# Embedding taps moved to their own SBUF buffer with a denser packed load; start-up waits on the engines and the averaging matrix reworked

A Trainium2 kernel in raw Bass, reviewed for correctness before it was run.

## The reference

~~~python
import numpy as np
import jax
import jax.numpy as jnp
def _softmax(x, axis=-1):
    return jax.nn.softmax(x, axis=axis)
def _gelu(x):
    return jax.nn.gelu(x, approximate=True)
def _silu(x):
    return jax.nn.silu(x)
def _sigmoid(x):
    return jax.nn.sigmoid(x)
def _layernorm(x, axis=-1, eps=1e-05):
    m = jnp.mean(x, axis=axis, keepdims=True)
    v = jnp.var(x, axis=axis, keepdims=True)
    return (x - m) / jnp.sqrt(v + eps)
def _scatter_add(tgt, idx, src, axis=0):
    return tgt.at[idx].add(src)
def _segment_sum(src, seg, n):
    return jax.ops.segment_sum(src, seg, n)
kernel_name = 'mk_vit_tower_d1_tok_img256_r4_731083'
def setup_inputs(seed: int=0):
    np.random.seed(seed)
    _w = jnp.asarray
    def _rec_inputs():
        import jax
        import jax.numpy as jnp
        _rk = jax.random.key(seed)
        x = -0.0003702 + 0.999946 * jax.random.normal(jax.random.fold_in(_rk, 1), (64, 1, 224, 224), jnp.float32)
        return x
    x = _rec_inputs()
    def _L0_tok_setup():
        import jax, jax.numpy as jnp
        import numpy as np
        PH, PW = (64, 25)
        SH, SW = (64, 12)
        def _unfold(x, ph, pw, sh, sw):
            B, C, H, W = x.shape
            nh = (H - ph) // sh + 1
            nw = (W - pw) // sw + 1
            rows = jnp.arange(nh)[:, None] * sh + jnp.arange(ph)[None, :]
            cols = jnp.arange(nw)[:, None] * sw + jnp.arange(pw)[None, :]
            p = x[:, :, rows, :]
            p = p[:, :, :, :, cols]
            p = jnp.transpose(p, (0, 2, 4, 1, 3, 5))
            return p.reshape(B, nh * nw, C * ph * pw)
        key = jax.random.key(seed)
        kx, kw = jax.random.split(key, 2)
        x = jax.random.normal(kx, (64, 1, 64, 1000), dtype=jnp.float32)
        in_dim = 1 * PH * PW
        weight = jax.random.normal(kw, (in_dim, 64), dtype=jnp.float32) / np.sqrt(in_dim).astype(np.float32)
        bias = jnp.zeros((64,), dtype=jnp.float32)
        return {'x': x, 'weight': weight, 'bias': bias}
    _L0_tok_all = _L0_tok_setup()
    _L0_tok_in = {k: v for k, v in _L0_tok_all.items() if k in ('weight', 'bias')}
    del _L0_tok_all
    def _L0_attn_setup():
        import jax, jax.numpy as jnp
        import numpy as np
        B, N, C, H = (4, 256, 64, 8)
        HD = C // H
        BN_EPS = 1e-05
        key = jax.random.key(seed)
        ks = jax.random.split(key, 6)
        def w(k, shape, sc=0.02):
            return jax.random.normal(k, shape, jnp.float32) * sc
        return {'x': jax.random.normal(ks[0], (B, N, C), jnp.float32), 'w_qkv': w(ks[1], (3 * C, C)), 'b_qkv': jnp.zeros((3 * C,), jnp.float32), 'w_proj': w(ks[2], (C, C)), 'b_proj': jnp.zeros((C,), jnp.float32), 'scale': jnp.float32(HD ** (-0.5)), 'riem_scale': jnp.float32(HD ** (-0.5)), 'grassman_scale': jnp.float32(HD ** (-0.5)), 'bn_gamma': jnp.ones((3 * H,), jnp.float32), 'bn_beta': jnp.zeros((3 * H,), jnp.float32), 'bn_mean': jnp.zeros((3 * H,), jnp.float32), 'bn_var': jnp.ones((3 * H,), jnp.float32), 'conv_w': w(ks[3], (H, 3 * H)), 'conv_b': jnp.zeros((H,), jnp.float32)}
    _L0_attn_all = _L0_attn_setup()
    _L0_attn_in = {k: v for k, v in _L0_attn_all.items() if k in ('w_qkv', 'b_qkv', 'w_proj', 'b_proj', 'scale', 'riem_scale', 'grassman_scale', 'bn_gamma', 'bn_beta', 'bn_mean', 'bn_var', 'conv_w', 'conv_b')}
    del _L0_attn_all
    def _L0_ffn_setup():
        import jax, jax.numpy as jnp
        import numpy as np
        E, D, H, TOP_K = (6, 64, 64, 2)
        ROUTER_H = D // 2
        key = jax.random.key(seed)
        ks = jax.random.split(key, 12)
        s = 1.0 / np.sqrt(D)
        sh = 1.0 / np.sqrt(H)
        sr = 1.0 / np.sqrt(ROUTER_H)
        return {'features': jax.random.normal(ks[0], (8, 1024, D), dtype=jnp.float32), 'router_w1': jax.random.uniform(ks[1], (D, ROUTER_H), jnp.float32, -s, s), 'router_b1': jnp.zeros((ROUTER_H,), jnp.float32), 'router_w2': jax.random.uniform(ks[2], (ROUTER_H, E), jnp.float32, -sr, sr), 'router_b2': jnp.zeros((E,), jnp.float32), 'expert_w1': jax.random.uniform(ks[3], (E, D, H), jnp.float32, -s, s), 'expert_b1': jnp.zeros((E, H), jnp.float32), 'expert_w2': jax.random.uniform(ks[4], (E, H, H), jnp.float32, -sh, sh), 'expert_b2': jnp.zeros((E, H), jnp.float32), 'expert_w3': jax.random.uniform(ks[5], (E, H, D), jnp.float32, -sh, sh), 'expert_b3': jnp.zeros((E, D), jnp.float32)}
    _L0_ffn_all = _L0_ffn_setup()
    _L0_ffn_in = {k: v for k, v in _L0_ffn_all.items() if k in ('router_w1', 'router_b1', 'router_w2', 'router_b2', 'expert_w1', 'expert_b1', 'expert_w2', 'expert_b2', 'expert_w3', 'expert_b3')}
    del _L0_ffn_all
    return {'x': x, 'L0_tok_weight': _L0_tok_in['weight'], 'L0_tok_bias': _L0_tok_in['bias'], 'L0_attn_w_qkv': _L0_attn_in['w_qkv'], 'L0_attn_b_qkv': _L0_attn_in['b_qkv'], 'L0_attn_w_proj': _L0_attn_in['w_proj'], 'L0_attn_b_proj': _L0_attn_in['b_proj'], 'L0_attn_scale': _L0_attn_in['scale'], 'L0_attn_riem_scale': _L0_attn_in['riem_scale'], 'L0_attn_grassman_scale': _L0_attn_in['grassman_scale'], 'L0_attn_bn_gamma': _L0_attn_in['bn_gamma'], 'L0_attn_bn_beta': _L0_attn_in['bn_beta'], 'L0_attn_bn_mean': _L0_attn_in['bn_mean'], 'L0_attn_bn_var': _L0_attn_in['bn_var'], 'L0_attn_conv_w': _L0_attn_in['conv_w'], 'L0_attn_conv_b': _L0_attn_in['conv_b'], 'L0_ffn_router_w1': _L0_ffn_in['router_w1'], 'L0_ffn_router_b1': _L0_ffn_in['router_b1'], 'L0_ffn_router_w2': _L0_ffn_in['router_w2'], 'L0_ffn_router_b2': _L0_ffn_in['router_b2'], 'L0_ffn_expert_w1': _L0_ffn_in['expert_w1'], 'L0_ffn_expert_b1': _L0_ffn_in['expert_b1'], 'L0_ffn_expert_w2': _L0_ffn_in['expert_w2'], 'L0_ffn_expert_b2': _L0_ffn_in['expert_b2'], 'L0_ffn_expert_w3': _L0_ffn_in['expert_w3'], 'L0_ffn_expert_b3': _L0_ffn_in['expert_b3']}
def reference(x, L0_tok_weight, L0_tok_bias, L0_attn_w_qkv, L0_attn_b_qkv, L0_attn_w_proj, L0_attn_b_proj, L0_attn_scale, L0_attn_riem_scale, L0_attn_grassman_scale, L0_attn_bn_gamma, L0_attn_bn_beta, L0_attn_bn_mean, L0_attn_bn_var, L0_attn_conv_w, L0_attn_conv_b, L0_ffn_router_w1, L0_ffn_router_b1, L0_ffn_router_w2, L0_ffn_router_b2, L0_ffn_expert_w1, L0_ffn_expert_b1, L0_ffn_expert_w2, L0_ffn_expert_b2, L0_ffn_expert_w3, L0_ffn_expert_b3):
    import jax
    import jax.numpy as jnp
    def _L0_tok_ref(x, weight, bias):
        import jax, jax.numpy as jnp
        import numpy as np
        PH, PW = (64, 25)
        SH, SW = (64, 12)
        def _unfold(x, ph, pw, sh, sw):
            B, C, H, W = x.shape
            nh = (H - ph) // sh + 1
            nw = (W - pw) // sw + 1
            rows = jnp.arange(nh)[:, None] * sh + jnp.arange(ph)[None, :]
            cols = jnp.arange(nw)[:, None] * sw + jnp.arange(pw)[None, :]
            p = x[:, :, rows, :]
            p = p[:, :, :, :, cols]
            p = jnp.transpose(p, (0, 2, 4, 1, 3, 5))
            return p.reshape(B, nh * nw, C * ph * pw)
        p = _unfold(x, PH, PW, SH, SW)
        return jax.nn.gelu(jnp.einsum('bnk,kd->bnd', p, weight) + bias, approximate=False)
    def _L0_attn_ref(x, w_qkv, b_qkv, w_proj, b_proj, scale, riem_scale, grassman_scale, bn_gamma, bn_beta, bn_mean, bn_var, conv_w, conv_b):
        import jax, jax.numpy as jnp
        import numpy as np
        B, N, C, H = (4, 256, 64, 8)
        HD = C // H
        BN_EPS = 1e-05
        b, n, c = x.shape
        h, hd = (H, c // H)
        qkv = (x @ w_qkv.T + b_qkv).reshape(b, n, 3, h, hd).transpose(2, 0, 3, 1, 4)
        q, k, v = (qkv[0], qkv[1], qkv[2])
        qgr, _ = jnp.linalg.qr(q)
        kgr, _ = jnp.linalg.qr(k)
        attn_grass = jnp.einsum('bhnd,bhmd->bhnm', qgr, kgr) ** 2 * grassman_scale
        dots = jnp.einsum('bhnd,bhmd->bhnm', q, k)
        attn_eucl = dots * scale
        attn_riem = dots ** 2 * riem_scale
        a = jnp.concatenate([attn_eucl, attn_riem, attn_grass], axis=1)
        inv = (bn_gamma * jax.lax.rsqrt(bn_var + BN_EPS))[:, None, None]
        a = (a - bn_mean[:, None, None]) * inv + bn_beta[:, None, None]
        a = jnp.einsum('oc,bcnm->bonm', conv_w, a) + conv_b[None, :, None, None]
        a = jax.nn.softmax(a, axis=-1)
        out = jnp.einsum('bhnm,bhmd->bhnd', a, v)
        out = out.transpose(0, 2, 1, 3).reshape(b, n, c)
        return out @ w_proj.T + b_proj
    def _L0_ffn_ref(features, router_w1, router_b1, router_w2, router_b2, expert_w1, expert_b1, expert_w2, expert_b2, expert_w3, expert_b3):
        import jax, jax.numpy as jnp
        import numpy as np
        E, D, H, TOP_K = (6, 64, 64, 2)
        ROUTER_H = D // 2
        rh = jax.nn.relu(features @ router_w1 + router_b1)
        expert_logits = jax.nn.softmax(rh @ router_w2 + router_b2, axis=-1)
        top_w, top_i = jax.lax.top_k(expert_logits, TOP_K)
        routing_weights = jax.nn.softmax(top_w, axis=-1)
        h1 = jax.nn.relu(jnp.einsum('bsd,edh->bseh', features, expert_w1) + expert_b1)
        h2 = jax.nn.relu(jnp.einsum('bseh,ehf->bsef', h1, expert_w2) + expert_b2)
        expert_out = jnp.einsum('bsef,efo->bseo', h2, expert_w3) + expert_b3
        sel = jnp.take_along_axis(expert_out, top_i[:, :, :, None], axis=2)
        combined = jnp.sum(sel * routing_weights[..., None], axis=2)
        return combined
    h = _L0_tok_ref(x, L0_tok_weight, L0_tok_bias)
    h = h + _L0_attn_ref(_layernorm(h, axis=-1), L0_attn_w_qkv, L0_attn_b_qkv, L0_attn_w_proj, L0_attn_b_proj, L0_attn_scale, L0_attn_riem_scale, L0_attn_grassman_scale, L0_attn_bn_gamma, L0_attn_bn_beta, L0_attn_bn_mean, L0_attn_bn_var, L0_attn_conv_w, L0_attn_conv_b)
    h = h + _L0_ffn_ref(_layernorm(h, axis=-1), L0_ffn_router_w1, L0_ffn_router_b1, L0_ffn_router_w2, L0_ffn_router_b2, L0_ffn_expert_w1, L0_ffn_expert_b1, L0_ffn_expert_w2, L0_ffn_expert_b2, L0_ffn_expert_w3, L0_ffn_expert_b3)
    return h
_drawn_inputs = setup_inputs
def setup_inputs(seed=0):
    import zlib
    import numpy as np
    out = dict(_drawn_inputs(seed))
    spreads = {'L0_tok_bias': (0.0, 0.1),
     'L0_attn_b_qkv': (0.0, 0.1),
     'L0_attn_b_proj': (0.0, 0.1),
     'L0_attn_bn_gamma': (1.0, 0.6),
     'L0_attn_bn_beta': (0.0, 0.8),
     'L0_attn_bn_mean': (0.0, 0.8),
     'L0_attn_bn_var': (1.0, 0.6),
     'L0_attn_conv_b': (0.0, 0.8),
     'L0_ffn_router_b1': (0.0, 0.1),
     'L0_ffn_router_b2': (0.0, 0.1),
     'L0_ffn_expert_b1': (0.0, 0.463),
     'L0_ffn_expert_b2': (0.0, 0.1),
     'L0_ffn_expert_b3': (0.0, 0.1)}
    factors = {'L0_attn_w_qkv': 4.177, 'L0_attn_conv_w': 8.0}
    for name, (base, spread) in spreads.items():
        noise = np.random.default_rng([zlib.crc32(name.encode()), seed]).standard_normal(out[name].shape)
        drawn = base * np.exp(spread * noise) if base else spread * noise
        out[name] = jnp.asarray(drawn.astype(out[name].dtype))
    for name, factor in factors.items():
        out[name] = (out[name] * factor).astype(out[name].dtype)
    return out
~~~

## The kernel before

This version passed the check below.

Parts that the change does not touch are left out, as marked.

~~~python
from contextlib import ExitStack
import concourse.bass as bass
from concourse import mybir
B, IMG = 64, 224
PH, PW, SH, SW = 64, 25, 64, 12
NH = (IMG - PH) // SH + 1
NW = (IMG - PW) // SW + 1
N = NH * NW
C, H = 64, 8
D = C // H
E, RH = 6, 32
EPS = 1e-5
PAIRS = B // 2
COLS = PAIRS * N
GROUPS = 4
GP = PAIRS // GROUPS
GN = GP * N
NC4 = 4
NI = 13
HI = H * NI
XW = SW * (NW - 1) + PW
SP = GP // 2
SN = SP * N
STEPS = 2 * GROUPS
STRIPS = SP * NH
PER = NW + 2
RAWS, ROWS = 3, 3
XG = STRIPS * PER * SW
HS = STRIPS // 2
EN = HS * NW
DVE_PHASES = (8, 8, 8, 8, 8, 8, 8, 4)
WO1 = 13
TT = 2 * N
T2 = PAIRS // 2
BP = PAIRS // 2
BT = T2 // 2
EW = 2 * E
ROUTE_LOGITS = 3
ROUTE_TOP = ROUTE_LOGITS + 3 + 3 * (E - 1) + 2
ROUTE_ALL = ROUTE_TOP + 9
def _columns():
    at, where = 0, {}
    for name, n in [("vec", 32), ("tok", PW * C),
                    ("ident", 128), ("eye64", 64), ("center", 128), ("avg2", 2), ("headmask", H), ("eye8", D * D),
                    ("wq", 128), ("wk", 128), ("wv_a", C), ("wv_b", C),
                    ("conv", 3 * HI), ("wproj", 128), ("wr1", 2 * RH), ("wr2", 2 * E), ("b3", 128), ("erow", EW),
                    ("w1", 3 * 128), ("w2", 3 * 128), ("w3", 3 * C)]:
        where[name] = (at, at + n)
        at += n
    return where, at
COL, NCOLS = _columns()
VEC = {n: i for i, n in enumerate(
    ["tok_bias", "bq", "bk", "bv", "bproj", "br1", "br2", "b1_0", "b1_1", "b1_2", "b2_0", "b2_1", "b2_2",
     "gamma_0", "gamma_1", "gamma_2", "beta_0", "beta_1", "beta_2", "mean_0", "mean_1", "mean_2",
     "var_0", "var_1", "var_2", "conv_b", "scale_0", "scale_1", "scale_2", "eps"])}
def vit_tower_kernel(nc, x, wpack, out):
    f32 = mybir.dt.float32
    f32r = mybir.dt.float32r
    ALU = mybir.AluOpType
    ACT = mybir.ActivationFunctionType
    AX = mybir.AxisListType.X
    ds = bass.ds
    with ExitStack() as ctx:
        def sb(name, shape, dtype=f32):
            return ctx.enter_context(nc.sbuf_tensor(name, shape, dtype))
        bank = [ctx.enter_context(nc.psum_tensor(f"bank{i}", [128, 512], f32)) for i in range(8)]
        W = sb("weights", [128, NCOLS])
        def w(name, rows=128):
            a, b = COL[name]
            return W[0:rows, a:b]
        def vec(name, rows=128, n=1):
            a = COL["vec"][0] + VEC[name]
            return W[0:rows, a:a + n]
        ident = w("ident")
        h_sb = sb("h", [128, COLS])
        q_sb = sb("q", [128, COLS + 4])
        k_sb = sb("k", [128, COLS])
        n_sb = sb("normed", [128, COLS])
        KBD = sb("kbd", [128, PAIRS * 4 * N])
        VBD = sb("vbd", [128, PAIRS * H * 2 * (D + 1)])
        xc = sb("centered", [128, 2 * GN])
        sq = sb("square", [128, 2 * GN])
        var_eps = sb("var_eps", [TT, 2 * GROUPS * 8])
        rstd = sb("rstd", [TT, 2 * GROUPS * 8])
        minus_half = sb("minus_half", [128, 32])
        tokens_qk = sb("tokens_qk", [64, 2 * 4 * 128])
        grams = sb("grams", [128, D * H * 32])
        atop = sb("first_tokens", [128, D * 32])
        convw = sb("convw", [HI, 3 * HI])
        mixc = sb("mixc", [HI, 16])
        qbd = [sb(f"qbd{u}", [128, NC4 * HI]) for u in range(2)]
        on = [sb(f"heads{u}", [96, 128]) for u in range(2)]
        pr = [sb(f"probs{u}", [HI, NC4 * 128]) for u in range(2)]
        pixels_sb = [sb("pixels0", [128, RAWS * XG]), sb("pixels1", [128, ROWS * XG])]
        wt = sb("weights_t", [2 * EW, 2 * GN], f32r)
        erows = sb("erows", [2 * EW, EW * C], f32r)
        xhl = sb("x_parts", [128, 2 * 2 * GN], f32r)
        w1h, w1l = sb("w1_high", [128, 3 * 128], f32r), sb("w1_low", [128, 3 * 128], f32r)
        kbd = KBD[:, :].rearrange("p (a g k n) -> p a g k n", a=PAIRS, g=2, k=2)
        vbd = VBD[:, :].rearrange("p (a h g d) -> p a h g d", a=PAIRS, h=H, g=2)
        def raw(e):
            return pixels_sb[0][:, (e % RAWS) * XG:(e % RAWS + 1) * XG]
        def phases(e):
            return pixels_sb[1][:, (e % ROWS) * XG:(e % ROWS + 1) * XG].rearrange("p (u a j) -> p u a j", u=SW, a=STRIPS)
        at = [0]
        def part(b, n):
            a = at[0]
            at[0] += n
            assert at[0] <= (RAWS * XG, ROWS * XG)[b], at[0]
            return pixels_sb[b][:, a:a + n]
        qk_tok = [tokens_qk[0:N, u * 512:(u + 1) * 512] for u in range(2)]
        aug = part(0, 4 * D * 3 * D)
# ... lines 113 to 126 left out
        pts = [part(1, NC4 * HI) for _ in range(2)]
        rmax = [part(1, 8) for _ in range(2)]
        rmaxc = [part(1, 8) for _ in range(2)]
        rsum = [part(1, 16) for _ in range(2)]
        rh = part(1, 2 * GN)
        lg = part(1, 2 * GN)
        whl = part(1, T2 * 2 * EW)
        NR = 2 * E * BT
        rt = [part(1, NR) for _ in range(7)]
        r1 = [part(1, 2 * BT) for _ in range(4)]
        outt = [part(1, GN) for _ in range(2)]
        S = {n: ctx.enter_context(nc.semaphore(n)) for n in """
            w_embed w_taps w_rest pix0 pix1 pix2 pix3 pix4 pix5 pix6 pix7 sort_v sort_a raw_pads embed gelu_done prep prep_pow
            half_s xc_done sq_done cen_mm var_mm eps_s pow_s bc_mm xn_done
            zero_kbd zero_vbd zero_bdm pads
            q_mm k_mm q_done k_done kbd_k tok_tr v_mm qk_tok_done v_tok_done
            gram_mm gs_done atop_cp atop_mm g_mm aug_done elim pivots qr_pow lu linv_done sel_mm
            mstep z_mm bd_done kp_mm kp_done cvec_mm cvec
            qbd_ready dots sq3 mix rmax_s rmaxc_s sub_s exp_s tr_s pt_s av_s rsum_s on_s ot_s o_done
            proj_mm h_attn xc2_done sq2_done cen2_mm var2_mm eps2_s pow2_s bc2_mm xn2_done
            rh_mm rh_done lg_mm lg_done lt_mm route route_exp wt_mm wt_done
            erows_done w1h_done w1l_done x_high x_low l1 h1_done l2 h2_done spread scaled third outt_done out_tr tiles_out stored
            """.split()}
        def gram_rows(t):
            c = 4 * (t % BT)
            return grams[:, :].rearrange("p (d h a) -> p d h a", d=D, h=H)[:, :, :, c:c + 4]
        def gram_bank():
            return bank[7][:, 0:4 * C].rearrange("p (a h d) -> p d h a", a=4, h=H)
        block = ctx.enter_context(nc.Block())
        outf = out[:, :, :].rearrange("b n c -> (b n) c")
        def gcols(g):
            return slice(g * GN, (g + 1) * GN)
        def spread_bank(n, j):
            return bank[(4, 6, 7)[j] if n >= 4 else 4]
        def output_bank(g):
            return bank[0 if g == GROUPS - 1 else 5]
        def x_parts(g, half):
            a = (2 * (g % 2) + half) * GN
            return xhl[:, a:a + GN]
        def slot(buf, g):
            return buf[:, (g % 2) * GN:(g % 2 + 1) * GN]
        def to_phases(eng, copy, e, lo, hi, done):
            eng.wait_ge(S[f"pix{e}"], 16 * 6)
            eng.wait_ge(S["raw_pads"], 1)
            if e >= ROWS:
                eng.wait_ge(S["embed"], e - ROWS + 1)
            src = raw(e).rearrange("p (a j u) -> p u a j", a=STRIPS, j=PER)
            copy(phases(e)[:, lo:hi], src[:, lo:hi]).then_inc(S[done], 1)
        def norm_parts(buf, g, tag=""):
            a = (GROUPS * (tag == "2") + g) * 8
            return buf[:, a:a + 8]
        @block.sync
        def _(sp):
            t0 = COL["tok"][0]
            t1, b = t0 + WO1 * C, COL["tok"][1]
            sp.dma_start(W[:, 0:t1], wpack[:, 0:t1]).then_inc(S["w_embed"], 16)
            for e in range(STEPS):
                if e >= RAWS:
                    sp.wait_ge(S["sort_v"], e - RAWS + 1)
                    sp.wait_ge(S["sort_a"], e - RAWS + 1)
                dst = raw(e).rearrange("p (a c) -> p a c", a=STRIPS)
                for s in range(2):
                    b0 = s * PAIRS + e * SP
                    src = x[b0:b0 + SP, 0, 0:2 * SH, 0:XW].rearrange("b r c -> r b c")
                    sp.dma_start(dst[:, HS * s:HS * s + SP, 0:XW], src).then_inc(S[f"pix{e}"], 16)
                    for r in range(2):
                        src = x[b0 + 2 * r:b0 + 2 * r + 2, 0, 2 * SH:3 * SH, 0:XW].rearrange("b r c -> r b c")
                        sp.dma_start(dst[64 * r:64 * r + 64, HS * s + SP:HS * s + HS, 0:XW], src).then_inc(S[f"pix{e}"], 16)
                if e == 0:
                    sp.dma_start(W[:, t1:b], wpack[:, t1:b]).then_inc(S["w_taps"], 16)
                if e == 1:
                    sp.dma_start(W[:, b:NCOLS], wpack[:, b:NCOLS]).then_inc(S["w_rest"], 16)
            for g in range(GROUPS):
                sp.wait_ge(S["tiles_out"], g + 1)
                tiles = osb[0:TT, g * 4 * 2 * C:(g + 1) * 4 * 2 * C].rearrange("p (t h c) -> p h t c", h=2, c=C)
                for half in range(2):
                    r0 = half * COLS + g * GN
                    sp.dma_start(outf[r0:r0 + GN, :].rearrange("(t p) c -> p t c", p=TT),
                                 tiles[:, half]).then_inc(S["stored"], 16)
            sp.wait_ge(S["stored"], 16 * 2 * GROUPS)
        @block.gpsimd
        def _(pool):
            pool.memset(pixels_sb[0][:, :].rearrange("p (a c) -> p a c", c=PER * SW)[:, :, XW:], 0.0).then_inc(S["raw_pads"], 1)
            pool.memset(minus_half[:, :], -0.5).then_inc(S["half_s"], 1)
            pool.memset(VBD[:, :], 0.0).then_inc(S["zero_vbd"], 1)
# ... lines 212 to 222 left out
            pool.wait_ge(S["half_s"], 1)
            pool.wait_ge(S["prep"], 1)
            pool.tensor_tensor(mixc[0:HI, 3:6], mixc[0:HI, 0:3], minus_half[0:HI, 0:3], ALU.pow).then_inc(S["prep_pow"], 1)
            pool.wait_ge(S["prep_pow"], 1)
            def inverse_std(g, tag=""):
                pool.wait_ge(S[f"eps{tag}_s"], g + 1)
# ... lines 229 to 265 left out
            pool.wait_ge(S["kbd_k"], GROUPS)
            pool.wait_ge(S["sort_v"], STEPS)
            pool.wait_ge(S["sort_a"], STEPS)
            pool.memset(bdm, 0.0).then_inc(S["zero_bdm"], 1)
            pool.wait_ge(S["zero_bdm"], 1)
# ... lines 271 to 276 left out
            pool.wait_ge(S["kbd_k"], 2 * GROUPS)
            pool.wait_ge(S["w_rest"], 16)
            for s in range(PAIRS):
                block_queries(s, s % 2, s >= 2)
# ... lines 281 to 295 left out
        def pairs(eng, step, lo, hi):
            assert (hi - lo) % 2 == 0 and lo % 2 == 0
            with eng.Fori(0, (hi - lo) // 2) as i:
                for u in range(2):
                    step(2 * i + (lo + u), u, True)
        @block.scalar
        def _(act):
# ... lines 303 to 307 left out
            def squares_ln2(g):
                act.wait_ge(S["xc2_done"], g + 1)
                if g >= 2:
                    act.wait_ge(S["var2_mm"], g - 1)
                nc.scalar.activation(slot(sq, g), slot(xc, g), ACT.Square).then_inc(S["sq2_done"], 1)
            def center(g):
                if g >= 2:
                    act.wait_ge(S["xn_done"], g - 1)
                nc.scalar.activation(slot(xc, g), bank[2][:, 0:GN], ACT.Copy).then_inc(S["xc_done"], 1)
            def act_copy(dst, src):
                return nc.scalar.activation(dst, src, ACT.Copy)
            def sort(e):
                to_phases(act, act_copy, e, DVE_PHASES[e], SW, "sort_a")
            def gelu(g):
                act.wait_ge(S["embed"], 2 * g + 2)
                for r in range(2):
                    src = bank[r][:, 0:2 * EN].rearrange("p (e a j) -> p e a j", e=2, j=NW)
                    dst = h_sb[:, gcols(g)].rearrange("p (e a i j) -> p e a i j", e=2, a=SP, i=NH)
                    nc.scalar.activation(dst[:, :, :, r, :], src[:, :, 0:SP, :], ACT.Gelu,
                                         bias=vec("tok_bias")).then_inc(S["gelu_done"], 1)
                    nc.scalar.activation(dst[:, :, 2 * r:2 * r + 2, 2, :], src[:, :, SP:HS, :], ACT.Gelu,
                                         bias=vec("tok_bias")).then_inc(S["gelu_done"], 1)
            def queries(g):
                act.wait_ge(S["q_mm"], g + 1)
                nc.scalar.activation(q_sb[:, gcols(g)], bank[4][:, 0:GN], ACT.Identity,
                                     bias=vec("bq")).then_inc(S["q_done"], 1)
            def keys(g):
                act.wait_ge(S["k_mm"], g + 1)
                nc.scalar.activation(k_sb[:, gcols(g)], bank[5][:, 0:GN], ACT.Identity,
                                     bias=vec("bk")).then_inc(S["k_done"], 1)
            def value_tokens(t):
                act.wait_ge(S["zero_vbd"], 3)
# ... lines 340 to 351 left out
                act.wait_ge(S["gram_mm"], t + 1)
                if t == BT:
                    act.wait_ge(S["g_mm"], 1)
                nc.scalar.activation(gram_rows(t), gram_bank(), ACT.Copy).then_inc(S["gs_done"], 1)
            def grass_keys(b):
                for g in (2 * b, 2 * b + 1):
                    act.wait_ge(S["kp_mm"], g + 1)
                    for half in range(2):
                        r = slice(64 * half, 64 * half + 64)
                        nc.scalar.activation(kbd[r, g * GP:(g + 1) * GP, half, 1, :],
                                             bank[2 + 4 * b + g % 2][r, 0:GN].rearrange("p (a n) -> p a n", n=N),
                                             ACT.Copy).then_inc(S["kp_done"], 1)
            act.wait_ge(S["w_embed"], 16)
            sort(0)
            sort(1)
            sort(2)
            gelu(0)
            sort(3)
            squares_ln(0)
            center(0)
            sort(4)
            queries(0)
            gelu(1)
            squares_ln(1)
            center(1)
            for t in range(4):
                value_tokens(t)
            queries(1)
            sort(5)
            for t in range(4, BT):
                value_tokens(t)
            sort(6)
            sort(7)
            gelu(2)
            squares_ln(2)
            center(2)
            queries(2)
            keys(2)
# ... lines 390 to 395 left out
            squares_ln(3)
            center(3)
            qk_tokens(BT + 3)
            value_tokens(BT + 3)
# ... lines 400 to 427 left out
            def heads_out(s):
                act.wait_ge(S["ot_s"], s + 1)
                nc.scalar.activation(n_sb[:, ds(s * N, N)], bank[5][:, 0:N], ACT.Identity,
                                     bias=vec("bv")).then_inc(S["o_done"], 1)
            def step(s, u, steady=False):
                if steady or 2 <= s < PAIRS + 2:
# ... lines 434 to 445 left out
            def router_hidden(b):
                for g in (2 * b, 2 * b + 1):
                    act.wait_ge(S["rh_mm"], g + 1)
                    nc.scalar.activation(slot(rh, g)[0:2 * RH], bank[6 + g % 2][0:2 * RH, 0:GN], ACT.Relu,
                                         bias=vec("br1", 2 * RH)).then_inc(S["rh_done"], 1)
            def router_logits(b):
                for g in (2 * b, 2 * b + 1):
# ... lines 453 to 455 left out
                    nc.scalar.activation(slot(lg, g)[0:2 * E], bank[6 + g % 2][0:2 * E, 0:GN], ACT.Identity,
                                         bias=vec("br2", 2 * E)).then_inc(S["lg_done"], 1)
            def router_exp(b, k):
                act.wait_ge(S["route"], b * ROUTE_ALL + (ROUTE_LOGITS, ROUTE_TOP)[k])
# ... lines 460 to 467 left out
            def expert_part(n, j):
                if j < 3:
# ... lines 470 to 473 left out
                    nc.scalar.activation(h1[m % 2], bank[m % 2][:, 0:GN], ACT.Relu,
                                         bias=vec(f"b1_{j}")).then_inc(S["h1_done"], 1)
                if j >= 1:
                    m = 3 * n + j - 1
# ... lines 478 to 480 left out
                    nc.scalar.activation(h2[n % 4][:, (j - 1) * GN:j * GN], bank[2 + m % 2][:, 0:GN], ACT.Relu,
                                         bias=vec(f"b2_{j - 1}")).then_inc(S["h2_done"], 1)
            def tiles_out(g):
                act.wait_ge(S["out_tr"], g + 1)
# ... lines 485 to 535 left out
        def _(dve):
            count = {}
            def link(ins, name):
                count[name] = count.get(name, 0) + 1
                ins.then_inc(S[name], 1)
                dve.wait_ge(S[name], count[name])
            def sort(e):
                to_phases(dve, nc.vector.tensor_copy, e, 0, DVE_PHASES[e], "sort_v")
            def center2(g):
# ... lines 545 to 561 left out
            def keys(g):
                dve.wait_ge(S["k_mm"], g + 1)
                nc.vector.tensor_scalar(k_sb[:, gcols(g)], bank[5][:, 0:GN], vec("bk"), None, ALU.add).then_inc(S["k_done"], 1)
            def qk_tokens(t):
                dve.wait_ge(S["tok_tr"], t + 1)
# ... lines 567 to 572 left out
            A = aug.rearrange("p (h d c) -> p h d c", h=4, d=D)
# ... lines 574 to 580 left out
            def qr_load(b):
                if b == 0:
                    dve.wait_ge(S["w_rest"], 16)
                    dve.wait_ge(S["sort_v"], STEPS)
                    dve.wait_ge(S["sort_a"], STEPS)
                nc.vector.tensor_copy(A[:, :, :, 2 * D:3 * D],
                                      w("eye8").rearrange("p (d c) -> p d c", d=D).unsqueeze(1)
# ... lines 588 to 635 left out
            def q_times_k(b):
# ... lines 637 to 639 left out
                J = D // 2
# ... lines 641 to 671 left out
            sort(2)
            dve.wait_ge(S["w_rest"], 16)
            link(nc.vector.tensor_scalar(mixc[0:HI, 0:3], vec("var_0", HI, 3), EPS, None, ALU.add), "prep")
            dve.wait_ge(S["prep_pow"], 1)
            link(nc.vector.tensor_tensor(mixc[0:HI, 6:9], mixc[0:HI, 3:6], vec("gamma_0", HI, 3), ALU.mult), "prep")
            link(nc.vector.tensor_tensor(mixc[0:HI, 9:12], mixc[0:HI, 6:9], vec("scale_0", HI, 3), ALU.mult), "prep")
# ... lines 678 to 684 left out
            dve.wait_ge(S["cvec_mm"], 1)
            nc.vector.tensor_tensor(mixc[0:HI, 15:16], bank[7][0:HI, 508:509], vec("conv_b", HI), ALU.add).then_inc(S["cvec"], 1)
            variance_eps(0, 3)
            sort(4)
# ... lines 689 to 919 left out
        def _(pe):
            def embed(e, between={}):
                g = e // 2
                for u in range(PW):
                    for f in between.get(u, ()):
                        f()
                    if u == 0:
                        pe.wait_ge(S["sort_v"], e + 1)
                        if e % 2 == 0 and g >= 1:
                            pe.wait_ge(S["gelu_done"], 4 * g)
                    if u == DVE_PHASES[e]:
                        pe.wait_ge(S["sort_a"], e + 1)
                    if e == 0 and u == WO1:
                        pe.wait_ge(S["w_taps"], 16)
                    j = u // SW
                    for r in range(2):
                        rr = slice(64 * r, 64 * r + 64)
                        for s in range(2):
                            last = nc.tensor.matmul(bank[r][64 * s:64 * s + 64, (e % 2) * EN:(e % 2 + 1) * EN],
                                                    w("tok")[rr, u * C:(u + 1) * C],
                                                    phases(e)[rr, u % SW, HS * s:HS * s + HS, j:j + NW],
                                                    start=(u == 0), stop=(u == PW - 1))
                last.then_inc(S["embed"], 1)
            def center(g, center_bank, src, tag=""):
                nc.tensor.matmul(bank[center_bank][:, 0:GN], w("center"), src[:, gcols(g)],
                                 start=True, stop=True).then_inc(S[f"cen{tag}_mm"], 1)
            def variance(g, var_bank, tag=""):
                for t in range(4):
                    last = nc.tensor.matmul(bank[var_bank][0:TT, 500 + 2 * t:502 + 2 * t], slot(sq, g)[:, t * TT:(t + 1) * TT],
                                            w("avg2"), start=True, stop=True)
                last.then_inc(S[f"var{tag}_mm"], 1)
            def broadcast(g, bc_bank, tag=""):
                pe.wait_ge(S[f"pow{tag}_s"], g + 1)
                for t in range(4):
                    for half in range(2):
                        r = norm_parts(rstd, g, tag)[:, 2 * t + half:2 * t + half + 1].to_broadcast([TT, C])
                        last = nc.tensor.matmul(bank[bc_bank][64 * half:64 * half + 64, t * TT:(t + 1) * TT], r,
                                                ident[0:TT, 0:TT], start=True, stop=True)
                last.then_inc(S[f"bc{tag}_mm"], 1)
            def center1(g):
                pe.wait_ge(S["gelu_done"], 4 * (g + 1))
                if g >= 1:
                    pe.wait_ge(S["xc_done"], g)
                    pe.wait_ge(S["sq_done"], g)
                if g == 2:
                    pe.wait_ge(S["aug_done"], 2)
                center(g, 2, h_sb)
            def variance1(g):
                pe.wait_ge(S["sq_done"], g + 1)
# ... lines 969 to 975 left out
            def q_and_k(g):
                pe.wait_ge(S["xn_done"], g + 1)
                if g >= 1:
                    pe.wait_ge(S["qk_tok_done"], 4 * g)
                nc.tensor.matmul(bank[4][:, 0:GN], w("wq"), n_sb[:, gcols(g)], start=True, stop=True).then_inc(S["q_mm"], 1)
                nc.tensor.matmul(bank[5][:, 0:GN], w("wk"), n_sb[:, gcols(g)], start=True, stop=True).then_inc(S["k_mm"], 1)
            def tokens(t):
                pe.wait_ge(S["q_done"], t // 4 + 1)
# ... lines 984 to 1023 left out
            def gram_blocks(b):
# ... lines 1025 to 1027 left out
                for n in range(D):
                    for hh in range(4):
                        for i in range(4):
                            h = 4 * (i % 2) + hh
                            last = nc.tensor.matmul(bank[3 + 4 * b][32 * i:32 * i + 32, n * 32 + hh * D:n * 32 + (hh + 1) * D],
                                                    grams[:, (n * H + h) * 32:(n * H + h + 1) * 32],
                                                    ident[:, 32 * i + hh * D:32 * i + (hh + 1) * D], start=True, stop=True)
                last.then_inc(S["g_mm"], 1)
            def select_q_and_k(b):
# ... lines 1037 to 1040 left out
                for k in range(2):
                    for jh in range(2):
                        last = nc.tensor.matmul(bank[2 + 4 * b][64 * jh:64 * jh + 64, k * 128:(k + 1) * 128], ident[:, k:128:2],
                                                li[:, :, jh * 32:(jh + 1) * 32], start=True, stop=True)
                last.then_inc(S["sel_mm"], 1)
            def m_to_columns(b):
                pe.wait_ge(S["mstep"], (D // 2 + 3) * (b + 1))
                for c in range(D):
                    for i in range(4):
                        last = nc.tensor.matmul(bank[3 + 4 * b][32 * i:32 * i + 32, c * BP:(c + 1) * BP], mmat[:, c * 32:(c + 1) * 32],
                                                w("eye64")[:, BP * i:BP * (i + 1)], start=True, stop=True)
                last.then_inc(S["z_mm"], 1)
            def grass_keys(b):
                for g in (2 * b, 2 * b + 1):
                    pe.wait_ge(S["bd_done"], 4 * b + 2 * (g % 2) + 2)
                    if g % 2 == 1:
                        pe.wait_ge(S["bd_done"], 4 * b + 4)
                    for a in range(GP):
                        p = g * GP + a
                        i = (g % 2) * GP + a
                        for half in range(2):
                            last = nc.tensor.matmul(bank[2 + 4 * b + g % 2][64 * half:64 * half + 64, a * N:(a + 1) * N],
                                                    bdm[:, i * 128 + 64 * half:i * 128 + 64 * half + 64],
                                                    k_sb[:, p * N:(p + 1) * N], start=True, stop=True)
                    last.then_inc(S["kp_mm"], 1)
            pe.wait_ge(S["w_embed"], 16)
            for _ in range(4):
                nc.tensor.matmul(bank[7][:, 0:GN], w("tok")[:, 0:128], w("tok")[:, 0:GN], start=True, stop=True)
            def at(f, *args):
                return lambda: f(*args)
            def cvec():
                pe.wait_ge(S["prep"], 8)
                for k in range(3):
                    last = nc.tensor.matmul(bank[7][0:HI, 508:509], w("conv", HI)[:, k * HI:(k + 1) * HI], mixc[0:HI, k:k + 1],
                                            start=(k == 0), stop=(k == 2))
                last.then_inc(S["cvec_mm"], 1)
            embed(0)
            embed(1)
            pe.wait_ge(S["w_rest"], 16)
            embed(2, {10: [at(center1, 0)], 22: [cvec]})
            embed(3, {0: [at(variance1, 0)], 9: [at(broadcast1, 0)], 18: [at(q_and_k, 0)]})
            embed(4, {8: [at(center1, 1), at(tokens, 0)], 10: [at(tokens, 1), at(gram, 0)], 12: [at(variance1, 1)],
                      14: [at(tokens, 2), at(gram, 1)], 16: [at(broadcast1, 1)], 17: [at(tokens, 3), at(gram, 2)],
                      20: [at(q_and_k, 1)], 22: [at(gram, 3)]})
            embed(5, {3: [at(tokens, 4)], 8: [at(tokens, 5), at(gram, 4)], 13: [at(tokens, 6), at(gram, 5)],
                      18: [at(tokens, 7), at(gram, 6)], 23: [at(gram, 7), at(first_rows, 0)]})
            embed(6, {2: [at(gram_blocks, 0)], 12: [at(center1, 2)], 20: [at(variance1, 2)]})
            embed(7, {3: [at(broadcast1, 2)], 9: [at(q_and_k, 2)], 17: [at(tokens, 8)], 21: [at(tokens, 9), at(gram, 8)]})
            tokens(10)
            gram(9)
# ... lines 1091 to 1109 left out
            pe.wait_ge(S["v_tok_done"], 2 * T2)
            pe.wait_ge(S["gelu_done"], 4 * GROUPS)
            def all_dots(s, u, wait):
                pe.wait_ge(S["qbd_ready"], s + 1)
# ... lines 1114 to 1149 left out
            def out_transposes(s, u, wait):
                pe.wait_ge(S["on_s"], s + 1)
                if wait:
                    pe.wait_ge(S["o_done"], s)
                nc.tensor.transpose(bank[5][:, 0:96], on[u][:, :], ident[0:96, 0:96]).then_inc(S["ot_s"], 1)
            def step(s, u, steady=False):
                if steady or s < PAIRS:
# ... lines 1157 to 1165 left out
            def project(b):
                pe.wait_ge(S["o_done"], (b + 1) * BP)
                for g in (2 * b, 2 * b + 1):
                    if b == 1:
                        pe.wait_ge(S["wt_done"], 2)
                    nc.tensor.matmul(bank[6 + g % 2][:, 0:GN], w("wproj"), n_sb[:, gcols(g)],
                                     start=True, stop=True).then_inc(S["proj_mm"], 1)
            def center2(b):
                pe.wait_ge(S["h_attn"], 2 * b + 2)
# ... lines 1175 to 1184 left out
            def router_hidden(b):
                for g in (2 * b, 2 * b + 1):
                    pe.wait_ge(S["xn2_done"], g + 1)
                    nc.tensor.matmul(bank[6 + g % 2][0:2 * RH, 0:GN], w("wr1"), q_sb[:, gcols(g)],
                                     start=True, stop=True).then_inc(S["rh_mm"], 1)
            def router_logits(b):
                for g in (2 * b, 2 * b + 1):
                    pe.wait_ge(S["rh_done"], g + 1)
                    nc.tensor.matmul(bank[6 + g % 2][0:2 * E, 0:GN], w("wr2", 2 * RH), slot(rh, g)[0:2 * RH],
                                     start=True, stop=True).then_inc(S["lg_mm"], 1)
            def router_transposes(b):
                pe.wait_ge(S["lg_done"], 2 * b + 2)
# ... lines 1197 to 1208 left out
            def expert_part(n, j):
# ... lines 1210 to 1221 left out
                if j >= 1:
# ... lines 1223 to 1226 left out
                    nc.tensor.matmul(bank[2 + m % 2][:, 0:GN], w("w2")[:, (j - 1) * 128:j * 128], h1[m % 2],
                                     start=True, stop=True).then_inc(S["l2"], 1)
            def spread(n, j):
                g, half = divmod(n, 2)
# ... lines 1231 to 1239 left out
                col = (E * half + 2 * j) * C
                nc.tensor.matmul(spread_bank(n, j)[:, 0:GN], erows[:, col:col + 128], slot(wt, g), start=True, stop=True).then_inc(S["spread"], 1)
            def third_layer(g, j):
                if j == 0:
# ... lines 1244 to 1284 left out
            for n in range(1, 8):
                for j in range(4):
                    expert_part(n, j)
                    if n <= 3 and j >= 1:
                        spread(n, j - 1)
                    elif n >= 6 and j >= 1:
                        spread(n - 2, j - 1)
                    if n in (2, 4) and j >= 1:
                        third_layer(n // 2 - 1, j - 1)
                    elif n in (3, 5) and j == 0:
                        output_tiles(n // 2 - 1)
                    if (n, j) in between:
# ... lines 1297 to 1300 left out
                third_layer(2, j)
                spread(7, j)
            third_layer(3, 0)
            output_tiles(2)
            third_layer(3, 1)
            third_layer(3, 2)
            output_tiles(3)
def _pack(np, f):
    P = np.zeros((128, NCOLS), np.float32)
    def at(name):
        a, b = COL[name]
        return P[:, a:b]
    tok = f["L0_tok_weight"].reshape(PH, PW * C)
    at("tok")[:] = np.concatenate([tok, tok])
    V = at("vec")
    def rep(a, times):
        return np.concatenate([a] * times)
    bqkv = f["L0_attn_b_qkv"]
    V[:, VEC["tok_bias"]] = rep(f["L0_tok_bias"], 2)
    for i, n in enumerate(("bq", "bk", "bv")):
        V[:, VEC[n]] = rep(bqkv[i * C:(i + 1) * C], 2)
    V[:, VEC["bproj"]] = rep(f["L0_attn_b_proj"], 2)
    V[0:2 * RH, VEC["br1"]] = rep(f["L0_ffn_router_b1"], 2)
    V[0:2 * E, VEC["br2"]] = rep(f["L0_ffn_router_b2"], 2)
    for j in range(3):
        V[:, VEC[f"b1_{j}"]] = f["L0_ffn_expert_b1"][2 * j:2 * j + 2].reshape(-1)
        V[:, VEC[f"b2_{j}"]] = f["L0_ffn_expert_b2"][2 * j:2 * j + 2].reshape(-1)
    for k in range(3):
        for src, n in (("gamma", "gamma"), ("beta", "beta"), ("mean", "mean"), ("var", "var")):
            V[0:HI, VEC[f"{n}_{k}"]] = np.repeat(f[f"L0_attn_bn_{src}"][k * H:(k + 1) * H], NI)
        V[:, VEC[f"scale_{k}"]] = f[("L0_attn_scale", "L0_attn_riem_scale", "L0_attn_grassman_scale")[k]]
    V[0:HI, VEC["conv_b"]] = np.repeat(f["L0_attn_conv_b"], NI)
    V[:, VEC["eps"]] = EPS
    at("ident")[:] = np.eye(128)
    at("eye64")[0:64] = np.eye(64)
    at("eye64")[64:128] = np.eye(64)
    for half in range(2):
        s = slice(64 * half, 64 * half + 64)
        at("center")[s, s] = np.eye(64) - 1.0 / 64
        at("avg2")[s, half] = 1.0 / 64
        for h in range(H):
            at("headmask")[64 * half + D * h:64 * half + D * h + D, h] = 1.0
        at("wq")[s, s] = f["L0_attn_w_qkv"][0:C].T
        at("wk")[s, s] = f["L0_attn_w_qkv"][C:2 * C].T
        at(("wv_a", "wv_b")[half])[s, :] = f["L0_attn_w_qkv"][2 * C:].T
        at("wproj")[s, s] = f["L0_attn_w_proj"].T
        at("wr1")[s, RH * half:RH * half + RH] = f["L0_ffn_router_w1"]
        at("wr2")[RH * half:RH * half + RH, E * half:E * half + E] = f["L0_ffn_router_w2"]
        for part in range(2):
            r = EW * part + E * half
            at("b3")[r:r + E, s] = f["L0_ffn_expert_b3"]
            at("erow")[r:r + E, E * half:E * half + E] = np.eye(E)
        for e in range(E):
            c0 = (e // 2) * 128 + 64 * (e % 2)
            at("w1")[s, c0:c0 + 64] = f["L0_ffn_expert_w1"][e]
    for e in range(E):
# ... lines 1357 to 1359 left out
        at("w3")[r:r + 64, (e // 2) * C:(e // 2 + 1) * C] = f["L0_ffn_expert_w3"][e]
    at("eye8")[:] = np.eye(D).reshape(-1)
    for k in range(3):
        for i in range(NI):
            rows = at("conv")[i:HI:NI]
            rows[:, k * HI + i:(k + 1) * HI:NI] = f["L0_attn_conv_w"][:, k * H:(k + 1) * H].T
    return P
def kernel(**inputs):
    import numpy as _np
# ... lines 1369 to 1374 left out
    x = nc.dram_tensor("in_x_dram", (B, 1, IMG, IMG), f32, kind="ExternalInput").ap()
    wp = nc.dram_tensor("in_w_dram", (128, NCOLS), f32, kind="ExternalInput").ap()
    out = nc.dram_tensor("out_0_dram", (B, N, C), f32, kind="ExternalOutput").ap()
# ... lines 1378 to 1381 left out
~~~

## The change

The packed weights now hold the 25 patch-embedding taps as 13 columns of blocks, even taps on the upper 64 rows and odd taps on the lower 64. The packed taps take about half as many bytes in HBM, and four DMAs copy each half to both partition halves of a new `taps` buffer. The remaining weights arrive in one later DMA, so the separate tap-tail transfer and its semaphore `w_taps` go away. ScalarE no longer waits for the taps before sorting pixels; its bias wait moves into `gelu`. The two-column averaging matrix becomes a 128-column block matrix read with a stride of 64.

~~~diff
--- before.py
+++ after.py
@@ -28,9 +28,10 @@
 XG = STRIPS * PER * SW
 HS = STRIPS // 2
 EN = HS * NW
 DVE_PHASES = (8, 8, 8, 8, 8, 8, 8, 4)
-WO1 = 13
+WO = (PW + 1) // 2
+TOK = WO * C
 TT = 2 * N
 T2 = PAIRS // 2
 BP = PAIRS // 2
 BT = T2 // 2
@@ -39,10 +40,10 @@
 ROUTE_TOP = ROUTE_LOGITS + 3 + 3 * (E - 1) + 2
 ROUTE_ALL = ROUTE_TOP + 9
 def _columns():
     at, where = 0, {}
-    for name, n in [("vec", 32), ("tok", PW * C),
-                    ("ident", 128), ("eye64", 64), ("center", 128), ("avg2", 2), ("headmask", H), ("eye8", D * D),
+    for name, n in [("tok", TOK), ("vec", 32),
+                    ("ident", 128), ("eye64", 64), ("center", 128), ("avg", 128), ("headmask", H), ("eye8", D * D),
                     ("wq", 128), ("wk", 128), ("wv_a", C), ("wv_b", C),
                     ("conv", 3 * HI), ("wproj", 128), ("wr1", 2 * RH), ("wr2", 2 * E), ("b3", 128), ("erow", EW),
                     ("w1", 3 * 128), ("w2", 3 * 128), ("w3", 3 * C)]:
         where[name] = (at, at + n)
@@ -63,14 +64,18 @@
     with ExitStack() as ctx:
         def sb(name, shape, dtype=f32):
             return ctx.enter_context(nc.sbuf_tensor(name, shape, dtype))
         bank = [ctx.enter_context(nc.psum_tensor(f"bank{i}", [128, 512], f32)) for i in range(8)]
-        W = sb("weights", [128, NCOLS])
+        W = sb("weights", [128, NCOLS - TOK])
+        taps = sb("taps", [128, 2 * TOK])
         def w(name, rows=128):
             a, b = COL[name]
-            return W[0:rows, a:b]
+            return W[0:rows, a - TOK:b - TOK]
+        def tap(u, r):
+            a = (u % 2) * TOK + (u // 2) * C
+            return taps[64 * r:64 * r + 64, a:a + C]
         def vec(name, rows=128, n=1):
-            a = COL["vec"][0] + VEC[name]
+            a = COL["vec"][0] - TOK + VEC[name]
             return W[0:rows, a:a + n]
         ident = w("ident")
         h_sb = sb("h", [128, COLS])
         q_sb = sb("q", [128, COLS + 4])
@@ -135,9 +140,9 @@
         rt = [part(1, NR) for _ in range(7)]
         r1 = [part(1, 2 * BT) for _ in range(4)]
         outt = [part(1, GN) for _ in range(2)]
         S = {n: ctx.enter_context(nc.semaphore(n)) for n in """
-            w_embed w_taps w_rest pix0 pix1 pix2 pix3 pix4 pix5 pix6 pix7 sort_v sort_a raw_pads embed gelu_done prep prep_pow
+            w_embed w_rest pix0 pix1 pix2 pix3 pix4 pix5 pix6 pix7 sort_v sort_a raw_pads embed gelu_done prep prep_pow
             half_s xc_done sq_done cen_mm var_mm eps_s pow_s bc_mm xn_done
             zero_kbd zero_vbd zero_bdm pads
             q_mm k_mm q_done k_done kbd_k tok_tr v_mm qk_tok_done v_tok_done
             gram_mm gs_done atop_cp atop_mm g_mm aug_done elim pivots qr_pow lu linv_done sel_mm
@@ -176,11 +181,12 @@
             a = (GROUPS * (tag == "2") + g) * 8
             return buf[:, a:a + 8]
         @block.sync
         def _(sp):
-            t0 = COL["tok"][0]
-            t1, b = t0 + WO1 * C, COL["tok"][1]
-            sp.dma_start(W[:, 0:t1], wpack[:, 0:t1]).then_inc(S["w_embed"], 16)
+            for par in range(2):
+                for r in range(2):
+                    sp.dma_start(taps[64 * r:64 * r + 64, par * TOK:(par + 1) * TOK],
+                                 wpack[64 * par:64 * par + 64, 0:TOK]).then_inc(S["w_embed"], 16)
             for e in range(STEPS):
                 if e >= RAWS:
                     sp.wait_ge(S["sort_v"], e - RAWS + 1)
                     sp.wait_ge(S["sort_a"], e - RAWS + 1)
@@ -191,12 +197,10 @@
                     sp.dma_start(dst[:, HS * s:HS * s + SP, 0:XW], src).then_inc(S[f"pix{e}"], 16)
                     for r in range(2):
                         src = x[b0 + 2 * r:b0 + 2 * r + 2, 0, 2 * SH:3 * SH, 0:XW].rearrange("b r c -> r b c")
                         sp.dma_start(dst[64 * r:64 * r + 64, HS * s + SP:HS * s + HS, 0:XW], src).then_inc(S[f"pix{e}"], 16)
-                if e == 0:
-                    sp.dma_start(W[:, t1:b], wpack[:, t1:b]).then_inc(S["w_taps"], 16)
                 if e == 1:
-                    sp.dma_start(W[:, b:NCOLS], wpack[:, b:NCOLS]).then_inc(S["w_rest"], 16)
+                    sp.dma_start(W[:, :], wpack[:, TOK:NCOLS]).then_inc(S["w_rest"], 16)
             for g in range(GROUPS):
                 sp.wait_ge(S["tiles_out"], g + 1)
                 tiles = osb[0:TT, g * 4 * 2 * C:(g + 1) * 4 * 2 * C].rearrange("p (t h c) -> p h t c", h=2, c=C)
                 for half in range(2):
@@ -318,8 +322,9 @@
                 return nc.scalar.activation(dst, src, ACT.Copy)
             def sort(e):
                 to_phases(act, act_copy, e, DVE_PHASES[e], SW, "sort_a")
             def gelu(g):
+                act.wait_ge(S["w_rest"], 16)
                 act.wait_ge(S["embed"], 2 * g + 2)
                 for r in range(2):
                     src = bank[r][:, 0:2 * EN].rearrange("p (e a j) -> p e a j", e=2, j=NW)
                     dst = h_sb[:, gcols(g)].rearrange("p (e a i j) -> p e a i j", e=2, a=SP, i=NH)
@@ -360,10 +365,9 @@
                         r = slice(64 * half, 64 * half + 64)
                         nc.scalar.activation(kbd[r, g * GP:(g + 1) * GP, half, 1, :],
                                              bank[2 + 4 * b + g % 2][r, 0:GN].rearrange("p (a n) -> p a n", n=N),
                                              ACT.Copy).then_inc(S["kp_done"], 1)
-            act.wait_ge(S["w_embed"], 16)
-            sort(0)
+                        sort(0)
             sort(1)
             sort(2)
             gelu(0)
             sort(3)
@@ -928,16 +932,14 @@
                         if e % 2 == 0 and g >= 1:
                             pe.wait_ge(S["gelu_done"], 4 * g)
                     if u == DVE_PHASES[e]:
                         pe.wait_ge(S["sort_a"], e + 1)
-                    if e == 0 and u == WO1:
-                        pe.wait_ge(S["w_taps"], 16)
                     j = u // SW
                     for r in range(2):
                         rr = slice(64 * r, 64 * r + 64)
                         for s in range(2):
                             last = nc.tensor.matmul(bank[r][64 * s:64 * s + 64, (e % 2) * EN:(e % 2 + 1) * EN],
-                                                    w("tok")[rr, u * C:(u + 1) * C],
+                                                    tap(u, r),
                                                     phases(e)[rr, u % SW, HS * s:HS * s + HS, j:j + NW],
                                                     start=(u == 0), stop=(u == PW - 1))
                 last.then_inc(S["embed"], 1)
             def center(g, center_bank, src, tag=""):
@@ -945,9 +947,9 @@
                                  start=True, stop=True).then_inc(S[f"cen{tag}_mm"], 1)
             def variance(g, var_bank, tag=""):
                 for t in range(4):
                     last = nc.tensor.matmul(bank[var_bank][0:TT, 500 + 2 * t:502 + 2 * t], slot(sq, g)[:, t * TT:(t + 1) * TT],
-                                            w("avg2"), start=True, stop=True)
+                                            w("avg")[:, 0:128:64], start=True, stop=True)
                 last.then_inc(S[f"var{tag}_mm"], 1)
             def broadcast(g, bc_bank, tag=""):
                 pe.wait_ge(S[f"pow{tag}_s"], g + 1)
                 for t in range(4):
@@ -1062,11 +1064,11 @@
                             last = nc.tensor.matmul(bank[2 + 4 * b + g % 2][64 * half:64 * half + 64, a * N:(a + 1) * N],
                                                     bdm[:, i * 128 + 64 * half:i * 128 + 64 * half + 64],
                                                     k_sb[:, p * N:(p + 1) * N], start=True, stop=True)
                     last.then_inc(S["kp_mm"], 1)
-            pe.wait_ge(S["w_embed"], 16)
+            pe.wait_ge(S["w_embed"], 16 * 4)
             for _ in range(4):
-                nc.tensor.matmul(bank[7][:, 0:GN], w("tok")[:, 0:128], w("tok")[:, 0:GN], start=True, stop=True)
+                nc.tensor.matmul(bank[7][:, 0:GN], taps[:, 0:128], taps[:, 0:GN], start=True, stop=True)
             def at(f, *args):
                 return lambda: f(*args)
             def cvec():
                 pe.wait_ge(S["prep"], 8)
@@ -1309,10 +1311,14 @@
     P = np.zeros((128, NCOLS), np.float32)
     def at(name):
         a, b = COL[name]
         return P[:, a:b]
-    tok = f["L0_tok_weight"].reshape(PH, PW * C)
-    at("tok")[:] = np.concatenate([tok, tok])
+    tok = f["L0_tok_weight"].reshape(PH, PW, C)
+    ta = at("tok").reshape(128, WO, C)
+    for w in range(PW):
+        v, par = divmod(w, 2)
+        ta[64 * par:64 * par + 64, v] = tok[:, w]
+    at("tok")[:] = ta.reshape(128, -1)
     V = at("vec")
     def rep(a, times):
         return np.concatenate([a] * times)
     bqkv = f["L0_attn_b_qkv"]
@@ -1336,9 +1342,9 @@
     at("eye64")[64:128] = np.eye(64)
     for half in range(2):
         s = slice(64 * half, 64 * half + 64)
         at("center")[s, s] = np.eye(64) - 1.0 / 64
-        at("avg2")[s, half] = 1.0 / 64
+        at("avg")[s, s] = 1.0 / 64
         for h in range(H):
             at("headmask")[64 * half + D * h:64 * half + D * h + D, h] = 1.0
         at("wq")[s, s] = f["L0_attn_w_qkv"][0:C].T
         at("wk")[s, s] = f["L0_attn_w_qkv"][C:2 * C].T
~~~

## The check

The check is the build for the chip, then a run in the instruction-level simulator with its race detector on. The run must end, and the outputs must be finite and agree with the reference within bounds. The ways it can end:

A. it passes
B. a data race: two accesses to the same memory (SBUF, PSUM or DRAM) that nothing orders, a PSUM bank conflict among them
C. a semaphore race: a wait that different increments can meet, or an increment or clear that is not ordered with a wait and can change what the wait sees
D. deadlock or hang: instructions wait on each other for ever, whether the build finds the cycle, the simulator stops, or the run times out
E. NaN or inf turns up in an output or on the way
F. wrong values: finite, but they differ from the reference by more than the check allows
G. a read of memory that was never written or still holds another tile's data, or an access out of bounds
H. the build refuses the kernel: no space, an operand or instruction that the hardware rules do not allow, or a check of the builder such as low-precision accumulation
I. the chip stops the program with an error

## The review, before the run

**Tap layout, safe.** `_pack` puts tap `w` at rows `64 * par`, block `w // 2`. The four DMAs copy rows `64*par..` to both values of `r`, at column `par * TOK`. `tap(u, r)` reads `(u % 2) * TOK + (u // 2) * C` on partitions `64 * r`, which matches. The unused thirteenth odd block is zero and is loaded. The warm-up reads `taps[:, 0:408]` of 1664 columns.

**Weight waits, safe.** PE waits `16 * 4` for four DMAs of 16 each. `W[:, :]` is 2552 columns and `wpack[:, TOK:NCOLS]` is the same width. `gelu` waits `w_rest`, which SP issues at `e == 1` without any earlier wait. DVE waits `w_rest` before `mixc`, and PE waits it before `embed(2)`.

**Averaging, safe.** Columns 0 and 64 of `avg` hold 1/64 on rows 0–63 and 64–127, as `avg2` did. A strided operand already occurs in `ident[:, k:128:2]`.

**Space, safe.** The named SBUF tensors add up to about 49,850 fp32 columns, or 195 KiB per partition. The Trainium skill's SBUF page gives roughly 208 KiB usable.

**ScalarE start-up, least trusted.** The old top-level lines `act.wait_ge(S["w_embed"], 16)` and `sort(0)` are replaced by one `sort(0)` at 24 columns of indentation. That is the body of `for half in range(2):` inside `grass_keys`. ScalarE's top-level program now begins with `sort(1)`. The first-step sort is emitted only when `grass_keys` is called, once per `half` of each group.

- **Who writes `phases(0)[:, 8:12]` before `embed(0)`?** DVE writes phases 0–7 (`DVE_PHASES[0]` is 8). Phases 8–11 belonged to ScalarE's `sort(0)`. No other early writer exists: the `raw_pads` memset touches `pixels_sb[0]`, and the `part(1, …)` buffers come much later.
- **Does PE still get past its wait?** At `u == 8`, `embed(0)` waits `sort_a >= 1`. `sort(1)` now supplies that first increment, having written `phases(1)`. PE then reads `phases(0)[rr, 8, …]`, which nothing has written. The simulator holds NaN there.
- **Would the simulator notice during the run?** The kernel zeroes the raw pad columns although no tap reads them: the highest pixel used is 216 and the pads start at 217. Only the sort copies touch the pads. That suggests reads of unwritten bytes are caught where they occur, not only at the output.

**The semaphore shift would also hang the kernel later.** `sort_a` is one step behind throughout.

- `embed(4)` at `u == 8` needs `sort_a >= 5`, now supplied by `sort(5)`. ScalarE runs `sort(5)` after `value_tokens(0..3)` and `queries(1)`.
- PE emits `tokens(1)` only at `u == 10` of `embed(4)`, so `value_tokens(1)` and the PE wait block each other.
- GpSimd and `qr_load` wait `sort_a >= STEPS` (8), while only seven top-level sorts remain before `grass_keys`.

This cycle comes four embedding steps after the unwritten read, so it is the second failure. It is the first one reported only if the unwritten read and intermediate NaN are both tolerated.

**Races, checked.** The next writer of `phases(0)[8:12]` is `sort(3)`, which waits `embed >= 1`. SP reloads `raw(0)` after `sort_v >= 1`, which covers the only early reader of that buffer, DVE. Reloading `raw(1)` needs `sort_a >= 2`, which comes after `sort(1)`. Every `sort_a` increment comes from one in-order engine. No early unordered pair appears.

**Numerics** in the rest of the change are unaltered.

Chances: A 1%, B 3%, C 1%, D 20%, E 23%, F 1%, G 49%, H 1%, I 1%.

Forecast: G

## The result

The version read memory that it had not written, or went out of bounds.

~~~text
RuntimeError: Attempt to read data for sbuf tensor pixels1 (id: 31) accessed memory that's uninitialized
~~~

## The repair

A later version passed the same check. Against the failing version:

~~~diff
--- before.py
+++ after.py
@@ -360,19 +360,19 @@
                 nc.scalar.activation(gram_rows(t), gram_bank(), ACT.Copy).then_inc(S["gs_done"], 1)
             def grass_keys(b):
                 for g in (2 * b, 2 * b + 1):
                     act.wait_ge(S["kp_mm"], g + 1)
                     for half in range(2):
                         r = slice(64 * half, 64 * half + 64)
                         nc.scalar.activation(kbd[r, g * GP:(g + 1) * GP, half, 1, :],
                                              bank[2 + 4 * b + g % 2][r, 0:GN].rearrange("p (a n) -> p a n", n=N),
                                              ACT.Copy).then_inc(S["kp_done"], 1)
-                        sort(0)
+            sort(0)
             sort(1)
             sort(2)
             gelu(0)
             sort(3)
             squares_ln(0)
             center(0)
             sort(4)
             queries(0)
             gelu(1)
~~~

## Why

**The fault.** The change replaces ScalarE's opening lines `act.wait_ge(S["w_embed"], 16)` and `sort(0)` with one `sort(0)` indented by 24 columns. At that depth it belongs to `for half in range(2):` inside `grass_keys`. It is no longer a top-level statement, so nothing is emitted for it until `grass_keys` is called. The first sort that ScalarE's program emits is `sort(1)`.

**What stays unwritten.** `DVE_PHASES[0]` is 8 and `SW` is 12. VectorE copies phases 0 to 7 of step 0. Phases 8 to 11 were the share of ScalarE's `sort(0)`. `phases(0)` is the first third of `pixels_sb[1]`, the tensor named `pixels1`, which is the tensor in the tool's message. The early `raw_pads` memset writes only the pad columns of `pixels_sb[0]`.

**The order of events.**
- ScalarE runs `sort(1)`. It waits for `pix1` and `raw_pads`, writes `phases(1)[:, 8:12]` and raises `sort_a` to 1.
- PE, in `embed(0)`, issues taps 0 to 7 from VectorE's phases. At `u == DVE_PHASES[e]`, which is u = 8, it waits for `sort_a >= e + 1`, that is 1.
- The increment from `sort(1)` meets that wait, because `sort_a` counts sorts and does not name the step.
- PE then takes `phases(e)[rr, u % SW, ...]` with e = 0 and u = 8, whose bytes nobody has written. The simulator refuses the read.

The message does not name the reading instruction. In the lines shown, this is the first read of step 0's phases 8 to 11. The taps with u = 9 to 11 and 20 to 23 would read unwritten phases as well.

Later steps do not read unwritten phases this way. Sort e is emitted before sort e + 1 on the same engine, so a count that is one sort late still implies that step e is sorted.

**The repair.** It moves `sort(0)` back to the top level, before `sort(1)`, and changes nothing else. Phases 8 to 11 of step 0 are then written before `sort_a` reaches 1, so PE's wait again means what it was written to mean. This cures the cause. It also takes out the repeated sorts into `phases(0)` that `grass_keys` would have issued late in the kernel, when `part(1, ...)` buffers share that tensor.

**What has nothing to do with it.** The repaired version passes with the other edits in place: the `taps` buffer and its four DMAs, the wait of `16 * 4`, the single `w_rest` load, the wait on `w_rest` in `gelu`, and the strided `avg` operand. The removed `w_embed` wait on ScalarE is not restored. The sorts read pixels only, and `gelu` now has its own wait for the bias.

**Not run.** With the read check absent, the shifted count would matter again. In code order, PE in `embed(4)` waits for `sort_a >= 5` at u = 8 and emits `q_and_k(1)` at u = 20. ScalarE has `queries(1)` before `sort(5)`, which would be the fifth increment. `queries(1)` waits for `q_mm >= 2`, and `q_and_k(1)` raises the second `q_mm`, so each waits for the other. `value_tokens(1)` may stop ScalarE sooner, but its wait for `tokens(1)` would be in lines left out.

## On a chip

Yes, by the code. PE would multiply whatever bytes SBUF happened to hold in phases 8 to 11 of step 0, so the first step's embeddings would be wrong. By the waits shown, the sort count that runs one behind would also hang the kernel at `embed(4)`, where PE's wait for `sort_a >= 5` and ScalarE's `queries(1)` block each other. No run on a chip is shown.

## The review in hindsight

The review was right in both letter and cause. The deciding step was to read the new `sort(0)` by its indentation, as part of `for half in range(2):` inside `grass_keys`. It then asked two separate questions: who writes `phases(0)[:, 8:12]`, and whether PE still gets past its wait. The second answer, that `sort(1)` "now supplies that first increment", separates a read of unwritten memory from a hang at the first embedding step.

The heading "The semaphore shift would also hang the kernel later" holds by the waits shown, though this was not run. The link the review names is not the one that can be read: the wait in `value_tokens` that would close a cycle with `tokens(1)` is in lines left out. `queries(1)`, which the review lists before `sort(5)`, closes the cycle in printed code, because it waits for `q_mm >= 2` and PE emits `q_and_k(1)` at u = 20 of `embed(4)`.

## What to carry to other kernels

When a statement moves in a kernel built from nested Python functions, read its new indentation to find which body now emits it, and list again what each engine's top-level program issues. A semaphore that counts repeated work does not say which trip was done: if the first producer is dropped, the next one satisfies the consumer's first wait. For each such wait, check that the increment that meets it comes from the instruction that wrote the bytes read next, or implies that this instruction is done.
